# A change to a kernel

A Trainium2 kernel in raw Bass. Each change is traced through the code before it is run; then its result is given, and at the end why.

## The inputs

From the reference program:

~~~python
kernel_name = 'mk_decoder_postln_d2_seqx_r8_881eb0'
~~~

The reference program's inputs, by name, type and shape:

~~~text
x: float32 [4, 512, 128]
ctx_1024: float32 [4, 77, 128]
L0_attn_w_q: float32 [16, 128, 64]
L0_attn_w_k: float32 [16, 128, 64]
L0_attn_w_v: float32 [16, 128, 64]
L0_attn_w_o: float32 [1024, 128]
L0_xattn_wq: float32 [128, 128]
L0_xattn_bq: float32 [128]
L0_xattn_wk: float32 [128, 128]
L0_xattn_bk: float32 [128]
L0_xattn_wv: float32 [128, 128]
L0_xattn_bv: float32 [128]
L0_xattn_wo: float32 [128, 128]
L0_xattn_bo: float32 [128]
L0_ffn_auxfree_bias: float32 [8]
L0_ffn_router_w: float32 [8, 128]
L0_ffn_w1: float32 [8, 128, 128]
L0_ffn_w2: float32 [8, 128, 128]
L1_attn_W_q: float32 [128, 128]
L1_attn_b_q: float32 [128]
L1_attn_W_k: float32 [128, 128]
L1_attn_b_k: float32 [128]
L1_attn_W_v: float32 [128, 128]
L1_attn_b_v: float32 [128]
L1_attn_W_o: float32 [128, 128]
L1_attn_b_o: float32 [128]
L1_xattn_Wq: float32 [128, 1024]
L1_xattn_Wkv: float32 [128, 2048]
L1_xattn_Wo: float32 [1024, 128]
L1_xattn_ln1_w: float32 [128]
L1_xattn_ln1_b: float32 [128]
L1_xattn_ln2_w: float32 [128]
L1_xattn_ln2_b: float32 [128]
L1_ffn_up: float32 [8, 256, 128]
L1_ffn_gate: float32 [8, 256, 128]
L1_ffn_down: float32 [8, 128, 256]
L1_ffn_router: float32 [8, 128]
L1_ffn_w_up_s: float32 [256, 128]
L1_ffn_w_gate_s: float32 [256, 128]
L1_ffn_w_down_s: float32 [128, 256]
~~~

## The kernel

This version passes the check below. Parts that the changes do not touch are left out, as marked.

~~~python
import math
from contextlib import ExitStack
import concourse.bass as bass
from concourse import mybir
F32 = mybir.dt.float32
F32R = mybir.dt.float32r
U32 = mybir.dt.uint32
ALU = mybir.AluOpType
ACT = mybir.ActivationFunctionType
AX = mybir.AxisListType.X
P = 128
BATCH = 4
T = 512
TT = T // P
CTX = 77
HEADS = 16
DH = 64
INNER = HEADS * DH
NC = INNER // P
DB = P // HEADS
EXP = 8
HID = 256
KEYS = T + CTX
KPAD = 592
KPIECE = KPAD // 2
TILES = HEADS * TT
CPAD = CTX + 1
EPS = 1e-5
TH = T // HEADS
def build(nc, a):
    with ExitStack() as ctx:
        def sb(name, shape, dt=F32):
            return ctx.enter_context(nc.sbuf_tensor(name, shape, dt))
        def sem(name):
            return ctx.enter_context(nc.semaphore(name))
        signals = []
        def sig(name):
            signals.append(sem(name))
            return signals[-1]
        def sigs(tag, names):
            return {n: sig(f"{n}_{tag}") for n in names.split()}
        ps = ctx.enter_context(nc.psum_tensor("ps", [P, 8, 512], F32))
        pair = [ps[:, 2 * i:2 * i + 2, :].rearrange("p b c -> p (b c)") for i in range(3)]
        OB, YB = ps[:, 6, :], ps[:, 7, :]
# ... lines 45 to 47 left out
        G = {n: (sb(f"g{n}_h", [P, HEADS, P], F32R), sb(f"g{n}_l", [P, HEADS, P], F32R)) for n in "AE"}
        split_w = {n: (sb(n + "_h", [P, w], F32R), sb(n + "_l", [P, w], F32R)) for n, w in
                   (("wvA", INNER), ("wvE", INNER), ("wqB", P), ("w1C", EXP * P), ("wD", 3 * P))}
        plain_w = {n: sb(n, s) for n, s in
                   (("woA", [P, NC, P]), ("woE", [P, NC, P]), ("wkB", [P, P]), ("wvB", [P, P]), ("woB", [P, P]),
                    ("w2C", [P, EXP, P]), ("woD", [P, P]), ("gateF", [P, EXP + 1, HID]), ("upF", [P, EXP + 1, HID]),
                    ("downF", [P, EXP + 1, 2, P]), ("rC", [P, EXP]), ("rF", [P, EXP]))}
        bqB, bkB, bD, lnE = sb("bqB", [P, 1]), sb("bkB", [P, 1]), sb("bD", [P, 3]), sb("lnE", [P, 4])
        rows_w = {n: sb(n, [P, w]) for n, w in (("bvB", P), ("boB", P), ("boD", P), ("biasC", EXP))}
        x_in, c_in, cz, cT = sb("x_in", [P, TT, P]), sb("c_in", [P, P]), sb("cz", [P, P]), sb("cT", [P, CTX])
        x0, x1, res = sb("x0", [P, TT, P]), sb("x1", [P, TT, P]), sb("res", [P, TT, P])
        keyh, keyl, key32 = sb("keyh", [P, KPAD], F32R), sb("keyl", [P, KPAD], F32R), sb("key32", [P, KPAD])
# ... lines 60 to 66 left out
        v_b = sb("v_b", [CTX, HEADS, DB + 1])
        AW, RW = 13031, 8192
# ... lines 69 to 79 left out
        V = V.rearrange("p (k n) -> p k n", k=5)
        ZT = rest[0:NC - 1] + [res[:].rearrange("p t d -> p (t d)")]
# ... lines 82 to 86 left out
        _, kb_h, kb_l = parts(arena_r, 8 * T, HEADS * CPAD, HEADS * CPAD)
        qb_h, qb_l = ys[0:2]
        kb = [v.rearrange("p (h j) -> p h j", h=HEADS) for v in (kb_h, kb_l)]
        k32, khB, klB = parts(x0[:].rearrange("p t d -> p (t d)"), CTX, CTX, CTX)
# ... lines 91 to 97 left out
        QW = HEADS * P
# ... lines 99 to 103 left out
        q_scratch = [nc.dram_tensor(f"q_scratch{n}", [2, DB, quarters, HEADS, P], F32, kind="Internal").ap()
                     for n, quarters in enumerate((1, 3))]
        k_scratch = [nc.dram_tensor(f"k_scratch{n}", [2, DB, quarters, 4, HEADS, TH], F32, kind="Internal").ap()
# ... lines 107 to 112 left out
        first_in, plain_in, w_hi, w_lo = sem("first_in"), sem("plain_weights_in"), sem("weights_hi"), sem("weights_lo")
# ... lines 114 to 125 left out
        B_ = sigs("B", "kv ksplit kb v q_mm q score sub prob tr pt pv ao aot_mm aot resid proj")
        C_ = sigs("C", "route gin gexp up act down acc")
        D_ = sigs("D", "resid zero qkv qk32 hi lo scratch0 scratch1 qk0 qk1 qk2 qk3 score negmax prob mask dsum rec w v r r_last spread ov proj")
        F_ = sigs("F", "route up silu h down acc")
# ... lines 130 to 143 left out
        PLAIN_IN = 16 * len(plain_loads)
        def head_and_rows(i):
            return 2 * (i // (2 * TT)) + i % 2, i % (2 * TT) // 2
# ... lines 147 to 149 left out
        def _(sp):
            for i in range(2):
                for dst, src in mix_loads[i]:
                    sp.dma_start(dst, src).then_inc(mix_in[i], 16)
            for (dst, src), name in zip(split_loads, split_w):
                sp.dma_start(dst, src).then_inc(split_in[name], 16)
            for dst, src in first_loads:
                sp.dma_start(dst, src).then_inc(first_in, 16)
            for dst, src in plain_loads:
                sp.dma_start(dst, src).then_inc(plain_in, 16)
        @block.gpsimd
        def _(pool):
            nc.gpsimd.memset(neg_half[:], -0.5).then_inc(const_ok, 1)
            nc.gpsimd.memset(euler[:], math.e).then_inc(const_ok, 1)
        @block.tensor
        def _(pe):
            for i, n in enumerate("AE"):
                pe.wait_ge(mix_in[i], 32)
                for h in range(HEADS):
                    pe.matmul(ps[:, 4 * i + h // 4, P * (h % 4):P * (h % 4) + P], raw_qk[2 * i][0:DH, h], raw_qk[2 * i + 1][0:DH, h],
                              start=True, stop=True).then_inc(g_mm, 1)
        @block.scalar
        def _(act):
            for i, n in enumerate("AE"):
                act.wait_ge(g_mm, HEADS * (i + 1))
                nc.scalar.mul(G[n][0][:].rearrange("p (b h) d -> p b (h d)", b=4), ps[:, 4 * i:4 * i + 4, :], DH ** -0.5
                              ).then_inc(g_hi, 1)
            for n, r in zip(split_w, raw):
                act.wait_ge(split_in[n], 16)
                nc.scalar.copy(split_w[n][0][:], r).then_inc(w_hi, 1)
            act.wait_ge(first_in, 16 * len(first_loads))
        @block.vector
        def _(dve):
            nc.vector.memset(key32[:, KEYS:KPAD], 0.0).then_inc(const_ok, 1)
            nc.vector.memset(x1[:], 0.0).then_inc(const_ok, 1)
            for i, n in enumerate("AE"):
                dve.wait_ge(g_hi, i + 1)
                for c in range(4):
                    g = [x[:, 4 * c:4 * c + 4, :].rearrange("p h d -> p (h d)") for x in G[n]]
                    ins = nc.vector.scalar_tensor_tensor(out=g[1], in0=ps[:, 4 * i + c, :], scalar=DH ** -0.5, in1=g[0].bitcast(F32),
                                                 op0=ALU.mult, op1=ALU.subtract)
                ins.then_inc(g_lo, 1)
            for i, ((h, l), r) in enumerate(zip(split_w.values(), raw)):
                dve.wait_ge(w_hi, i + 1)
                nc.vector.tensor_tensor(l[:], r, h[:].bitcast(F32), ALU.subtract).then_inc(w_lo, 1)
            dve.wait_ge(g_lo, 2)
            nc.vector.memset(ps[:, 5, 0:P], 0.0).then_inc(const_ok, 1)
# ... lines 197 to 202 left out
        def _(sp):
            one = bass.ds(b, 1)
            sp.dma_start(a["out"][one].rearrange("o p t d -> (o p) t d"), x1[:]).then_inc(stored, 16)
            for i in range(2):
                sp.wait_ge(D_["hi"] if i == 0 else D_["lo"], 1)
                sp.dma_start(q_scratch[0][i].rearrange("x u c t -> c x u t"), qk_hl[i][:, 0:P]).then_inc(D_["scratch0"], 16)
            for i in range(2):
                sp.wait_ge(D_["hi"] if i == 0 else D_["lo"], 2)
                sp.dma_start(k_scratch[0][i].rearrange("x u e c t -> c x (u e) t"), qk_hl[2 + i][:, 0:P]).then_inc(D_["scratch0"], 16)
            for i in range(2):
                sp.dma_start(q_scratch[1][i].rearrange("x u c t -> c x u t"), qk_hl[i][:, P:T]).then_inc(D_["scratch1"], 16)
            sp.wait_ge(D_["zero"], 1)
            sp.wait_ge(D_["scratch0"], 16 * 4)
            for u in range(4):
                if u == 1:
                    for i in range(2):
                        sp.dma_start(k_scratch[1][i].rearrange("x u e c t -> c x (u e) t"), qk_hl[2 + i][:, P:T]
                                     ).then_inc(D_["scratch1"], 16)
                    sp.wait_ge(D_["scratch1"], 16 * 4)
                if u >= 2:
                    sp.wait_ge(D_["score"], 4 * (u - 1))
                part, at = min(u, 1), max(u - 1, 0)
                for n in range(2):
                    rows = slice(2 * DB * n, 2 * DB * n + 2 * DB)
                    sp.dma_start(qk_parts[u % 2][rows].bitcast(F32), q_scratch[part][:, :, at].rearrange("r x c t -> (r x) (c t)")
                                 ).then_inc(D_[f"qk{u}"], 16)
                    src = k_scratch[part][n, :, at].rearrange("x e c t -> x (e c t)")[None].to_broadcast([2, DB, QW])
                    sp.dma_start(qk_parts[2 + u % 2][rows].bitcast(F32), src).then_inc(D_[f"qk{u}"], 16)
            sp.wait_ge(xn_ok, 7)
            for dst, src in batch_inputs(one):
                sp.dma_start(dst, src).then_inc(loaded, 16)
            sp.wait_ge(loaded, 64)
            sp.wait_ge(stored, 16)
        @block.gpsimd
        def _(pool):
            def inverse_root(b, k, rows=P, n=TT):
                pool.wait_ge(var_ok, k + 1)
                nc.gpsimd.tensor_tensor(rstd[0:rows, 0:n], veps[0:rows, 0:n], neg_half[0:rows, 0:n], ALU.pow).then_inc(rstd_ok, 1)
            inverse_root(b, 0, CTX, 1)
            pool.wait_ge(B_["ksplit"], 1)
            for x, src in zip(kb, (khB, klB)):
                ins = nc.gpsimd.tensor_tensor(x[:, :, 0:CTX], src[:, None, :].to_broadcast([P, HEADS, CTX]),
                                              head_mask[:][:, :, None].to_broadcast([P, HEADS, CTX]), ALU.mult)
            ins.then_inc(B_["kb"], 1)
            inverse_root(b, 1)
            pool.wait_ge(xn_ok, 2)
            nc.gpsimd.tensor_tensor(xb.rearrange("p (t d) -> p t d", t=TT), x0[:], rows_w["boB"][:][:, None, :].to_broadcast([P, TT, P]),
                                    ALU.add).then_inc(B_["resid"], 1)
            inverse_root(b, 2)
            pool.wait_ge(C_["gin"], 1)
            nc.gpsimd.tensor_tensor(gl[:], euler[:], gl[:], ALU.pow).then_inc(C_["gexp"], 1)
            pool.wait_ge(xn_ok, 3)
            nc.gpsimd.memset(arena_r[:].bitcast(F32), 0.0).then_inc(D_["zero"], 1)
            inverse_root(b, 3)
            pool.wait_ge(xn_ok, 4)
            nc.gpsimd.tensor_tensor(xd.rearrange("p (t d) -> p t d", t=TT), x0[:],
                                    rows_w["boD"][:][:, None, :].to_broadcast([P, TT, P]), ALU.add).then_inc(D_["resid"], 1)
            for e in range(HEADS):
                pool.wait_ge(D_["prob"], 4 * e + 4)
                if e >= 1:
                    pool.wait_ge(D_["dsum"], e)
                v = ex[e % 2].rearrange("p (i k) -> p i k", k=640)[:, :, 0:P]
                nc.gpsimd.tensor_tensor(dg, v, ident[:, None, :].to_broadcast([P, 4, P]), ALU.mult).then_inc(D_["mask"], 1)
                if e % 4 == 0 and e > 0:
                    u = e // 4 - 1
                    c = slice(16 * u, 16 * u + 16)
                    pool.wait_ge(D_["rec"], u + 1)
                    nc.gpsimd.tensor_tensor(diag[:, c], diag[:, c], rec[:, c], ALU.mult).then_inc(D_["w"], 1)
                    pool.wait_ge(D_["w"], u + 1)
                    nc.gpsimd.tensor_tensor(*weights_spread(u), ALU.mult).then_inc(D_["r"], 1)
            inverse_root(b, 4)
            inverse_root(b, 5)
            inverse_root(b, 6)
            inverse_root(b, 7)
        @block.tensor
        def _(pe):
            def mm(out, lhsT, rhs, start=True, stop=True):
                return pe.matmul(out, lhsT, rhs, start=start, stop=stop, skip_group_check=True)
            def mm3(out, lhsT, rhs):
                (lh, ll), (rh, rl) = lhsT, rhs
                mm(out, lh, rh, stop=False)
                mm(out, lh, rl, start=False, stop=False)
                return mm(out, ll, rh, start=False)
            def cols(pieces, at):
                return [p[:, at] for p in pieces]
            XT = (xh, xl)
            tok = [slice(P * t, P * t + P) for t in range(TT)]
            def transpose_x(b, k, src):
                pe.wait_ge(xn_ok, k + 1)
                for t in range(TT):
                    ins = pe.transpose(YB[:, tok[t]], src[:, t], ident[:])
                ins.then_inc(xt_mm, 1)
            def attention(b, s, n, wv, nk, wo, kx):
                pe.wait_ge(xl_ok, kx)
                wv = split_w[wv]
                key = [slice(P * k, P * k + P) for k in range(TT)] + [slice(T, KEYS)]
                rows = [P] * TT + [CTX]
                for g in range(2 * nk):
                    k, half = divmod(g, 2)
                    if g >= 4:
                        pe.wait_ge(s["v_act"] if g % 2 == 0 else s["v_dve"], (g - 4) // 2 + 1)
                    mm3(ps[0:rows[k], g % 4, :], cols((keyh, keyl), key[k]),
                                     cols(wv, slice(512 * half, 512 * half + 512))).then_inc(s["v_mm"], 1)
                def mix_head(h):
                    if h >= 1:
                        pe.wait_ge(s["y_lo"], h)
                    mm3(YB, [g[:, h, :] for g in G[n]], XT).then_inc(s["y_mm"], 1)
                mix_head(0)
                mix_head(1)
                pe.wait_ge(s["v_act"], nk)
                pe.wait_ge(s["v_dve"], nk)
                for i in range(TILES + 6):
                    if i < TILES:
                        h, q = head_and_rows(i)
                        if i % (2 * TT) == 0:
                            pe.wait_ge(s["y_lo"], h + 2)
                        if i >= 2:
                            pe.wait_ge(s["prob"], i - 1)
                        lhsT = (y_h[h % 4][:, tok[q]], y_l[h % 4][:, tok[q]])
                        if nk == TT:
                            ins = mm3(pair[i % 2][:, 0:T], lhsT, XT)
                        else:
                            for w in range(2):
                                at = 512 - KPIECE + w * KPIECE
                                ins = mm3(pair[i % 2][:, at:at + KPIECE], lhsT,
                                          cols((keyh, keyl), slice(w * KPIECE, w * KPIECE + KPIECE)))
                        ins.then_inc(s["score"], 1)
                        if i % (2 * TT) in (0, 3) and h - h % 2 + 2 < HEADS:
                            mix_head(h - h % 2 + (2 if i % (2 * TT) == 0 else 3))
                    if i >= 6:
                        j = (i - 6) // 2 * 2
                        h, q = head_and_rows(j)
                        if i % 2 == 0:
                            pe.wait_ge(s["pt"], j + 2)
                            if q == 0 and h >= 2:
                                pe.wait_ge(s["z"], h // 2)
                        for k in range((nk + 1) // 2) if i % 2 == 0 else range((nk + 1) // 2, nk):
                            for hh in range(2):
                                ins = mm(ps[DH * hh:DH * hh + DH, 6, tok[q]],
                                         V[0:rows[k], k, DH * (h + hh):DH * (h + hh) + DH],
                                         pt[(j + hh) % 4][0:rows[k], k, :], start=k == 0, stop=k == nk - 1)
                        if i % 2 == 1:
                            ins.then_inc(s["pv"], 1)
                    if 3 <= i < TILES + 3:
                        j = i - 3
                        pe.wait_ge(s["norm"], j + 1)
                        if nk == TT:
                            bank = ps[:, 4 + j % 2, :]
                            if j >= 2:
                                pe.wait_ge(s["pt"], j - 1)
                        else:
                            bank = pair[2]
                            if j >= 1:
                                pe.wait_ge(s["pt"], j)
                        for k in range(nk):
                            ins = pe.transpose(bank[0:rows[k], P * k:P * k + P], pr[j % 4][:, key[k]], ident[:])
                        ins.then_inc(s["tr"], 1)
                pe.wait_ge(s["z"], NC)
                pe.wait_ge(plain_in, PLAIN_IN)
                for q in range(TT):
                    for c in range(NC):
                        ins = mm(YB[:, tok[q]], ZT[c][:, tok[q]], plain_w[wo][:, c, :],
                                 start=c == 0, stop=c == NC - 1)
                ins.then_inc(s["proj"], 1)
            def project(b, s, ready, srcT, w, out):
                pe.wait_ge(ready, 1)
                for t in range(TT):
                    ins = mm(out[:, tok[t]], srcT[:, tok[t]], w[:])
                ins.then_inc(s["proj"], 1)
            def small_heads_kv(b):
                mm(ps[:, 4, 0:CTX], plain_w["wkB"][:], cT[:])
                mm(ps[0:CTX, 5, 0:P], cT[:], plain_w["wvB"][:]).then_inc(B_["kv"], 1)
            def small_heads(b):
                s = B_
                pe.wait_ge(xl_ok, 2)
                mm3(ps[:, 7, :], cols(split_w["wqB"], slice(0, P)), XT).then_inc(s["q_mm"], 1)
                pe.wait_ge(s["kb"], 1)
                pe.wait_ge(s["v"], 1)
                pe.wait_ge(s["q"], 1)
                for n in range(2 * TT + 3):
                    if n < 2 * TT:
                        i, half = divmod(n, 2)
                        if n >= 2:
                            pe.wait_ge(s["sub"], n - 1)
                        for g in (2 * half, 2 * half + 1):
                            at = slice(4 * CPAD * g, 4 * CPAD * (g + 1))
                            ins = mm3(ps[:, g, 0:4 * CPAD], (qb_h[:, tok[i]], qb_l[:, tok[i]]), (kb_h[:, at], kb_l[:, at]))
                        ins.then_inc(s["score"], 1)
                    m = n - 2
                    if 0 <= m < 2 * TT:
                        pe.wait_ge(s["prob"], m + 1)
                        for g in range(2):
                            if m >= 1:
                                pe.wait_ge(s["pt"], 2 * m + g - 1)
                            for h in range(4):
                                ins = pe.transpose(ps[0:CTX, 4 + g, P * h:P * h + P], pb[m % 4][:, 4 * g + h, :], ident[:])
                            ins.then_inc(s["tr"], 1)
                    m = n - 3
                    if m >= 0:
                        q, half = divmod(m, 2)
                        pe.wait_ge(s["pt"], 2 * m + 2)
                        if half == 0 and q >= 2:
                            pe.wait_ge(s["ao"], q - 1)
                        for h in range(8):
                            at = (DB + 1) * (8 * half + h)
                            ins = mm(ps[:, 6 + q % 2, at:at + DB + 1], pbt[m % 2][0:CTX, h, :], v_b[:, 8 * half + h, :])
                        ins.then_inc(s["pv"], 1)
                for t in range(TT):
                    pe.wait_ge(s["ao"], t + 1)
                    ins = pe.transpose(ps[:, 0, tok[t]], aoB[:, tok[t]], ident[:])
                ins.then_inc(s["aot_mm"], 1)
                project(b, s, s["aot"], aoT, plain_w["woB"], OB)
            def route(b, s, w):
                for t in range(TT):
                    ins = mm(YB[:, EXP * t:EXP * t + EXP], key32[:, tok[t]], plain_w[w][:])
                ins.then_inc(s["route"], 1)
            def gelu_experts(b):
                s = C_
                pe.wait_ge(x32_ok, 1)
                route(b, s, "rC")
                pe.wait_ge(xl_ok, 3)
                for e in range(EXP + 1):
                    if e < EXP:
                        if e >= 2:
                            pe.wait_ge(s["act"], e - 1)
                        mm3(ps[:, e % 2, :], cols(split_w["w1C"], slice(P * e, P * e + P)), XT).then_inc(s["up"], 1)
                    if e >= 1:
                        d = e - 1
                        pe.wait_ge(s["act"], e)
                        if d >= 4:
                            pe.wait_ge(s["acc"], d - 3)
                        for t in range(TT):
                            ins = mm(ps[:, 2 + d % 4, tok[t]], ht[d % 2][:, 0, tok[t]], plain_w["w2C"][:, d, :])
                        ins.then_inc(s["down"], 1)
            def diagonal_attention(b):
                s = D_
                pe.wait_ge(xl_ok, 4)
                for i in range(3):
                    mm3(ps[:, i, :], cols(split_w["wD"], slice(P * i, P * i + P)), XT).then_inc(s["qkv"], 1)
                for e in range(HEADS):
                    u = e // 4
                    if e % 4 == 0:
                        pe.wait_ge(s[f"qk{u}"], 64)
                    if e == 0:
                        pe.wait_ge(s["v"], 1)
                    if e >= 2:
                        pe.wait_ge(s["prob"], 4 * (e - 1))
                    for i in range(4):
                        ins = mm(ps[:, 4 * (e % 2) + i, :], ks[u % 2][:, e % 4, 4 * i:4 * i + 4, :].rearrange("p c t -> p (c t)"),
                                 qs[u % 2][:, :, TH * (e % 4):TH * (e % 4) + TH])
                    ins.then_inc(s["score"], 1)
                pe.wait_ge(s["prob"], 4 * (HEADS - 1))
                pe.wait_ge(s["r"], 3)
                for u in range(TT):
                    if u == TT - 1:
                        pe.wait_ge(s["r_last"], 1)
                    for i in range(4):
                        ins = mm(ps[:, 0 if u < TT - 1 else 2, tok[u]], spread[:, i, :], rr[:, i, tok[u]], start=i == 0, stop=i == 3)
                    if u >= TT - 2:
                        ins.then_inc(s["spread"], 1)
                for t in range(TT):
                    pe.wait_ge(s["ov"], 1 if t < TT - 1 else 2)
                    ins = mm(ps[:, 1, tok[t]], ovT[:, tok[t]], plain_w["woD"][:])
                ins.then_inc(s["proj"], 1)
            def swiglu_experts(b):
                s = F_
                pe.wait_ge(x32_ok, 2)
                for j in range(2 * EXP + 4):
                    if j == 2:
                        route(b, s, "rF")
                    if j < 2 * EXP + 2:
                        e, c = divmod(j, 2)
                        if j >= 2:
                            pe.wait_ge(s["h"], j - 1)
                        mm(ps[:, 2 * (j % 2), :], plain_w["gateF"][:, e, P * c:P * c + P], key32[:, 0:T])
                        mm(ps[:, 2 * (j % 2) + 1, :], plain_w["upF"][:, e, P * c:P * c + P], key32[:, 0:T]).then_inc(s["up"], 1)
                    if j >= 3 and j % 2 == 1:
                        d = (j - 3) // 2
                        pe.wait_ge(s["h"], 2 * d + 2)
                        if d >= 2:
                            pe.wait_ge(s["acc"], d - 1)
                        for t in range(TT):
                            for c in range(2):
                                ins = mm(ps[:, 4 + d % 2, tok[t]], ht[d % 2][:, c, tok[t]], plain_w["downF"][:, d, c, :],
                                         start=c == 0, stop=c == 1)
                        ins.then_inc(s["down"], 1)
            small_heads_kv(b)
            attention(b, att["A"], "A", "wvA", TT, "woA", 1)
            transpose_x(b, 1, x0)
            small_heads(b)
            transpose_x(b, 2, x1)
            gelu_experts(b)
            transpose_x(b, 3, x0)
            diagonal_attention(b)
            pe.wait_ge(xn_ok, 1)
            pe.transpose(OB[:, 0:CTX], cz[0:CTX, :], ident[0:CTX, 0:CTX]).then_inc(xt_mm, 1)
            transpose_x(b, 5, x0)
            attention(b, att["E"], "E", "wvE", TT + 1, "woE", 5)
            transpose_x(b, 6, x0)
            swiglu_experts(b)
        @block.scalar
        def _(act):
            def x_hi(b, j, src=None):
                if src is None:
                    act.wait_ge(xt_mm, j)
                    nc.scalar.copy(xh, YB).then_inc(xh_ok, 1)
                else:
                    nc.scalar.copy(keyh[:, 0:src.shape[1]], src).then_inc(xh_ok, 1)
            def attention(b, s, nk):
                rows = [P] * TT + [CTX]
                width = T if nk == TT else KEYS
                at = 0 if nk == TT else 512 - KPIECE
                for g in range(0, 2 * nk, 2):
                    k = g // 2
                    act.wait_ge(s["v_mm"], g + 1)
                    nc.scalar.copy(V[0:rows[k], k, 0:512], ps[0:rows[k], g % 4, :]).then_inc(s["v_act"], 1)
                def mix_hi(h):
                    act.wait_ge(s["y_mm"], h + 1)
                    nc.scalar.copy(y_h[h % 4], YB).then_inc(s["y_hi"], 1)
                mix_hi(0)
                mix_hi(1)
                for i in range(TILES + 3):
                    if i < TILES:
                        act.wait_ge(s["negmax"], i + 1)
                        if i >= 4:
                            act.wait_ge(s["tr"], i - 3)
                        nc.scalar.activation(pr[i % 4][:, 0:width], pair[i % 2][:, at:at + width], ACT.Exp,
                                             bias=negm[:, i:i + 1], accum_out=sums[:, i:i + 1]).then_inc(s["prob"], 1)
                    j = i - 3
                    if j >= 0:
                        act.wait_ge(s["tr"], j + 1)
                        if j >= 4:
                            act.wait_ge(s["pv"], (j - 4) // 2 + 1)
                        src = ps[:, 4 + j % 2, :] if nk == TT else pair[2][:, 0:P * nk]
                        nc.scalar.copy(ptf[j % 4][:, 0:P * nk], src).then_inc(s["pt"], 1)
                    h = i // (2 * TT) * 2 + 2
                    if i % (2 * TT) in (0, 3) and h < HEADS:
                        mix_hi(h if i % (2 * TT) == 0 else h + 1)
# ... lines 541 to 543 left out
            for n in range(2 * TT + 2):
                if n < 2 * TT:
                    act.wait_ge(s["sub"], n + 1)
                    nc.scalar.activation(pb[n % 4], pb[n % 4], ACT.Exp).then_inc(s["prob"], 1)
                m = n - 2
                if m >= 0:
                    if m >= 2:
                        act.wait_ge(s["pv"], m - 1)
                    for g in range(2):
                        act.wait_ge(s["tr"], 2 * m + g + 1)
                        nc.scalar.copy(pbtf[m % 2][0:CTX, 4 * P * g:4 * P * g + 4 * P], ps[0:CTX, 4 + g, :]).then_inc(s["pt"], 1)
            act.wait_ge(s["aot_mm"], 1)
            nc.scalar.copy(aoT, ps[:, 0, :]).then_inc(s["aot"], 1)
            act.wait_ge(x32_ok, 1)
            x_hi(b, 2, key32[:, 0:T])
            s = C_
            for e in range(EXP):
                act.wait_ge(s["up"], e + 1)
                if e >= 2:
                    act.wait_ge(s["down"], e - 1)
                nc.scalar.activation(ht[e % 2][:, 0, :], ps[:, e % 2, :], ACT.Gelu).then_inc(s["act"], 1)
            x_hi(b, 3)
            s = D_
            for i, src in enumerate((qd, kd)):
                act.wait_ge(s["qk32"], i + 1)
                nc.scalar.copy(qk_hl[2 * i].bitcast(F32R), src).then_inc(s["hi"], 1)
            for e in range(HEADS):
                act.wait_ge(s["negmax"], e + 1)
                if e >= 2:
                    act.wait_ge(s["mask"], e - 1)
                for i in range(4):
                    c = 4 * e + i
                    nc.scalar.activation(ex[e % 2][:, T * i:T * i + T], ps[:, 4 * (e % 2) + i, :], ACT.Exp,
                                                      bias=negm[:, c:c + 1], accum_out=sums[:, c:c + 1]).then_inc(s["prob"], 1)
            act.wait_ge(key_ok, 1)
            x_hi(b, 4, key32[:])
            attention(b, att["E"], TT + 1)
            s = F_
            for j in range(2 * EXP + 2):
                act.wait_ge(s["up"], j + 1)
                if j >= 2:
                    act.wait_ge(s["h"], j - 1)
                nc.scalar.activation(silu[j % 2], ps[:, 2 * (j % 2), :], ACT.Silu).then_inc(s["silu"], 1)
        @block.vector
        def _(dve):
            v = nc.vector
            steps = [0]
            def link(ins):
                steps[0] += 1
                ins.then_inc(vstep, 1)
                dve.wait_ge(vstep, steps[0])
            def over(t, shape, axis):
                at = [slice(None)] * t.ndim
                at.insert(axis, None)
                return t[tuple(at)].to_broadcast(shape)
            def norm(b, k, src, dst, rows=P, n=TT):
                for t in range(n):
                    ins = v.bn_stats(stats[0:rows, t, :], src[0:rows, t, :])
                link(ins)
                for t in range(n):
                    ins = v.bn_aggr(mv[0:rows, t, :], stats[0:rows, t, :])
                link(ins)
                v.tensor_scalar(veps[0:rows, 0:n], mv[0:rows, 0:n, 1], EPS, None, ALU.add).then_inc(var_ok, 1)
                dve.wait_ge(rstd_ok, k + 1)
                if k == 2:
                    dve.wait_ge(stored, 16)
                for t in range(n):
                    ins = v.tensor_scalar(dst[0:rows, t, :], src[0:rows, t, :], mv[0:rows, t, 0:1], rstd[0:rows, t:t + 1],
                                          ALU.subtract, ALU.mult)
                return ins.then_inc(xn_ok, 1)
            def x_copy(b, k):
                dve.wait_ge(xt_mm, k)
                v.tensor_copy(key32[:, 0:T], YB).then_inc(x32_ok, 1)
            def x_lo(b, j, src=None, width=T):
                dve.wait_ge(xh_ok, j)
                v.tensor_tensor(keyl[:, 0:width], YB if src is None else src, keyh[:, 0:width].bitcast(F32),
                                         ALU.subtract).then_inc(xl_ok, 1)
            def attention(b, s, nk):
                rows = [P] * TT + [CTX]
                width = T if nk == TT else KEYS
                at = 0 if nk == TT else 512 - KPIECE
                for g in range(1, 2 * nk, 2):
                    k = g // 2
                    dve.wait_ge(s["v_mm"], g + 1)
                    v.tensor_copy(V[0:rows[k], k, 512:1024], ps[0:rows[k], g % 4, :]).then_inc(s["v_dve"], 1)
                def mix_lo(h):
                    dve.wait_ge(s["y_hi"], h + 1)
                    v.tensor_tensor(y_l[h % 4], YB, y_h[h % 4].bitcast(F32), ALU.subtract).then_inc(s["y_lo"], 1)
                mix_lo(0)
                mix_lo(1)
                for i in range(TILES + 6):
                    if i < TILES:
                        dve.wait_ge(s["score"], i + 1)
                        v.tensor_reduce(negm[:, i:i + 1], pair[i % 2][:, at:at + width], AX, ALU.max,
                                        negate=True).then_inc(s["negmax"], 1)
                    if i >= 2 * TT + 5 and i % (2 * TT) == 5:
                        c = i // (2 * TT) - 1
                        dve.wait_ge(s["pv"], TT * (c + 1))
                        v.tensor_copy(ZT[c], OB).then_inc(s["z"], 1)
                    if 1 <= i <= TILES:
                        j = i - 1
                        dve.wait_ge(s["prob"], j + 1)
                        link(v.reciprocal(rec[:, j:j + 1], sums[:, j:j + 1]))
                        v.tensor_scalar(pr[j % 4][:, 0:width], pr[j % 4][:, 0:width], rec[:, j:j + 1], None, ALU.mult
                                        ).then_inc(s["norm"], 1)
                        h = i // (2 * TT) * 2 + 2
                        if i % (2 * TT) in (1, 4) and h < HEADS:
                            mix_lo(h if i % (2 * TT) == 1 else h + 1)
                dve.wait_ge(s["proj"], 1)
            tiles = lambda t: t.rearrange("p (t d) -> p t d", t=TT)
            def small_heads_kv(b):
                s = B_
                dve.wait_ge(s["kv"], 1)
                for x in kb:
                    v.memset(x.bitcast(F32)[:, :, CTX:CPAD], 0.0)
                v.memset(v_b[:, :, DB:DB + 1], 1.0)
                link(v.tensor_scalar(k32, ps[:, 4, 0:CTX], bkB[:, 0:1], None, ALU.add))
                link(v.tensor_copy(khB.bitcast(F32R), k32))
                v.tensor_tensor(klB.bitcast(F32R), k32, khB, ALU.subtract).then_inc(s["ksplit"], 1)
                v.tensor_tensor(v_b[:, :, 0:DB], ps[0:CTX, 5, 0:P].rearrange("p (h d) -> p h d", h=HEADS),
                                rows_w["bvB"][0:CTX].rearrange("p (h d) -> p h d", h=HEADS), ALU.add).then_inc(s["v"], 1)
            def small_heads(b):
                s = B_
                dve.wait_ge(s["q_mm"], 1)
                link(v.tensor_scalar(q32, YB, bqB[:, 0:1], DB ** -0.5, ALU.add, ALU.mult))
                link(v.tensor_copy(qb_h, q32))
                v.tensor_tensor(qb_l, q32, qb_h.bitcast(F32), ALU.subtract).then_inc(s["q"], 1)
                for n in range(2 * TT + 4):
                    if n < 2 * TT:
                        half = n % 2
                        S = ps[:, 2 * half:2 * half + 2, 0:4 * CPAD].rearrange("p b (h j) -> p b h j", h=4)[:, :, :, 0:CTX]
                        m = negm[:, 8 * n:8 * n + 8].rearrange("p (b h) -> p b h", b=2)
                        dve.wait_ge(s["score"], n + 1)
                        link(v.tensor_reduce(m, S, AX, ALU.max))
                        if n >= 4:
                            dve.wait_ge(s["tr"], 2 * (n - 4) + 2)
                        v.tensor_tensor(pb[n % 4].rearrange("p (b h) j -> p b h j", b=2), S,
                                        over(m, [P, 2, 4, CTX], 3), ALU.subtract).then_inc(s["sub"], 1)
                    if n >= 5 and n % 2 == 1:
                        q = (n - 5) // 2
                        c = slice(HEADS * q, HEADS * q + HEADS)
                        dve.wait_ge(s["pv"], 2 * q + 2)
                        o = ps[:, 6 + q % 2, 0:HEADS * (DB + 1)].rearrange("p (h d) -> p h d", h=HEADS)
                        link(v.reciprocal(rec[:, c], o[:, :, DB]))
                        v.tensor_tensor(aoB[:, P * q:P * q + P].rearrange("p (h d) -> p h d", h=HEADS), o[:, :, 0:DB],
                                        over(rec[:, c], [P, HEADS, DB], 2), ALU.mult).then_inc(s["ao"], 1)
                dve.wait_ge(s["proj"], 1)
            def pick(b, scores):
# ... lines 692 to 698 left out
            def one_hot(dst, n):
                return v.tensor_tensor(dst[:], over(expert_no[:], [P, TT, EXP], 1),
                                       idxf[:, :, n:n + 1].to_broadcast([P, TT, EXP]), ALU.is_equal)
            def accumulate(b, s, e, x, bank, weighted=True):
                dve.wait_ge(s["down"], e + 1)
                if e >= 1:
# ... lines 705 to 714 left out
            def gelu_experts(b):
                s = C_
                dve.wait_ge(s["route"], 1)
                logits = YB[:, 0:TT * EXP].rearrange("p (t e) -> p t e", t=TT)
                v.tensor_copy(lg[:], logits)
                link(v.tensor_tensor(biased[:], logits, over(rows_w["biasC"][:], [P, TT, EXP], 1), ALU.add))
                pick(b, biased)
                one_hot(oh1, 0)
                link(one_hot(oh2, 1))
                for n, oh in enumerate((oh1, oh2)):
                    link(v.tensor_tensor(tmp[:], lg[:], oh[:], ALU.mult))
                    link(v.tensor_reduce(gl[:, :, n:n + 1], tmp[:], AX, ALU.add))
                link(v.tensor_reduce(gm[:], gl[:], AX, ALU.max))
                v.tensor_tensor(gl[:], gl[:], over(gm[:], [P, TT, 2], 2), ALU.subtract).then_inc(s["gin"], 1)
                dve.wait_ge(s["gexp"], 1)
                link(v.tensor_reduce(gs[:], gl[:], AX, ALU.add))
                link(v.reciprocal(gr[:], gs[:]))
                link(v.tensor_tensor(gl[:], gl[:], over(gr[:], [P, TT, 2], 2), ALU.mult))
                v.tensor_tensor(comb[:], oh1[:], gl[:, :, 0:1].to_broadcast([P, TT, EXP]), ALU.mult)
                link(v.tensor_tensor(tmp[:], oh2[:], gl[:, :, 1:2].to_broadcast([P, TT, EXP]), ALU.mult))
                link(v.tensor_tensor(comb[:], comb[:], tmp[:], ALU.add))
                for e in range(EXP):
                    accumulate(b, s, e, x1, 2 + e % 4)
                dve.wait_ge(s["acc"], EXP)
            def diagonal_attention(b):
                s = D_
                for i, dst in enumerate((qd, kd)):
                    dve.wait_ge(s["qkv"], i + 1)
                    v.tensor_scalar(dst, ps[:, i, :], bD[:, i:i + 1], P ** -0.5, ALU.add, ALU.mult).then_inc(s["qk32"], 1)
                for i, src in enumerate((qd, kd)):
                    dve.wait_ge(s["hi"], i + 1)
                    v.tensor_tensor(qk_hl[2 * i + 1].bitcast(F32R), src, qk_hl[2 * i], ALU.subtract).then_inc(s["lo"], 1)
                dve.wait_ge(s["qkv"], 3)
                v.tensor_scalar(vT, ps[:, 2, :], bD[:, 2:3], None, ALU.add).then_inc(s["v"], 1)
                for e in range(HEADS + 1):
                    if e < HEADS:
                        dve.wait_ge(s["score"], e + 1)
                        v.tensor_reduce(negm[:, 4 * e:4 * e + 4], ps[:, 4 * (e % 2):4 * (e % 2) + 4, :], AX,
                                                       ALU.max, negate=True).then_inc(s["negmax"], 1)
                    if e >= 1:
                        dve.wait_ge(s["mask"], e)
                        v.tensor_reduce(diag[:, 4 * e - 4:4 * e], dg, AX, ALU.add).then_inc(s["dsum"], 1)
                    if e >= 1 and e % 4 == 0:
                        c = slice(4 * e - 16, 4 * e)
                        v.reciprocal(rec[:, c], sums[:, c]).then_inc(s["rec"], 1)
                dve.wait_ge(s["rec"], 4)
                link(v.tensor_tensor(diag[:, c], diag[:, c], rec[:, c], ALU.mult))
                v.tensor_tensor(*weights_spread(TT - 1), ALU.mult).then_inc(s["r_last"], 1)
                for u, (bank, at) in enumerate(((0, slice(0, T - P)), (2, slice(T - P, T)))):
                    dve.wait_ge(s["spread"], u + 1)
                    v.tensor_tensor(ovT[:, at], ps[:, bank, at], vT[:, at], ALU.mult).then_inc(s["ov"], 1)
                dve.wait_ge(s["proj"], 1)
            def swiglu_experts(b):
                s = F_
                for j in range(2 * EXP + 2):
                    e, c = divmod(j, 2)
                    if j == 2:
                        dve.wait_ge(s["route"], 1)
                        link(v.tensor_copy(lg[:], YB[:, 0:TT * EXP].rearrange("p (t e) -> p t e", t=TT)))
                        pick(b, lg)
                        link(one_hot(comb, 0))
                    dve.wait_ge(s["silu"], j + 1)
                    if e >= 2 and c == 0:
                        dve.wait_ge(s["down"], e - 1)
                    v.tensor_tensor(ht[e % 2][:, c, :], ps[:, 2 * (j % 2) + 1, :], silu[j % 2], ALU.mult).then_inc(s["h"], 1)
                    if c == 1 and e >= 1:
                        accumulate(b, s, e - 1, x0, 4 + (e - 1) % 2)
                accumulate(b, s, EXP, x0, 4 + EXP % 2, weighted=False)
                dve.wait_ge(s["acc"], EXP + 1)
            link(v.tensor_copy(xh, xT_in))
            v.tensor_tensor(xl, xT_in, xh.bitcast(F32), ALU.subtract).then_inc(xl_ok, 1)
            norm(b, 0, c_in[:].rearrange("p (o d) -> p o d", o=1), cz[:].rearrange("p (o d) -> p o d", o=1), CTX, 1)
            small_heads_kv(b)
            attention(b, att["A"], TT)
            link(v.scalar_tensor_tensor(out=res[:], in0=x_in[:], scalar=2.0, in1=tiles(YB), op0=ALU.mult, op1=ALU.add))
            norm(b, 1, res, x0)
            x_lo(b, 1)
            small_heads(b)
            dve.wait_ge(B_["resid"], 1)
            link(v.tensor_tensor(res[:], tiles(OB), tiles(xb), ALU.add))
            norm(b, 2, res, x1)
            x_copy(b, 2)
            x_lo(b, 2, key32[:, 0:T])
            gelu_experts(b)
            norm(b, 3, res, x0)
            x_lo(b, 3)
            diagonal_attention(b)
# ... lines 802 to 808 left out
            dve.wait_ge(xt_mm, 5)
            v.tensor_scalar(key32[:, 0:T], YB, lnE[:, 2:3], lnE[:, 3:4], ALU.mult, ALU.add).then_inc(key_ok, 1)
            x_lo(b, 4, key32[:], KPAD)
            attention(b, att["E"], TT + 1)
# ... lines 813 to 822 left out
        loop.close()
        nc.sync.dma_start(a["out"][0], x1[:]).then_inc(last_stored, 16)
        nc.sync.wait_ge(last_stored, 16)
def kernel(**inputs):
# ... lines 827 to 832 left out
    def by_head(w):
        return w.transpose(2, 1, 0)
    def out_proj(w):
        return w.reshape(NC, P, P).transpose(1, 0, 2)
    wkv = x["L1_xattn_Wkv"]
    part, col = np.arange(P), np.arange(P)
    after = [1, 2, 3, 0]
# ... lines 840 to 842 left out
    arrays = {
# ... lines 844 to 848 left out
        "expert_no": np.tile(np.arange(EXP, dtype=f32), (P, 1)),
# ... lines 850 to 868 left out
    aps = {k: nc.dram_tensor(k + "_dram", v.shape, mybir.dt.from_np(v.dtype), kind="ExternalInput").ap()
           for k, v in arrays.items()}
    aps["out"] = nc.dram_tensor("out_dram", (BATCH, P, TT, P), F32, kind="ExternalOutput").ap()
# ... lines 872 to 876 left out
~~~

## The check

Each version is built for the chip and then run in the instruction-level simulator with its race detector on. The run must end, and the outputs must be finite and agree with the reference within bounds. A version can fail by a data race, a semaphore race, a deadlock, NaN or inf, wrong values, a read of memory that it has not written, or a refusal by the build. The simulator fills memory that was never written with NaN and refuses most reads of bytes that still belong to an earlier tile.

## Change 1, to the kernel above

~~~diff
--- before.py
+++ after.py
@@ -297,25 +297,31 @@
                 wv = split_w[wv]
                 key = [slice(P * k, P * k + P) for k in range(TT)] + [slice(T, KEYS)]
                 rows = [P] * TT + [CTX]
-                for g in range(2 * nk):
-                    k, half = divmod(g, 2)
-                    if g >= 4:
-                        pe.wait_ge(s["v_act"] if g % 2 == 0 else s["v_dve"], (g - 4) // 2 + 1)
-                    mm3(ps[0:rows[k], g % 4, :], cols((keyh, keyl), key[k]),
-                                     cols(wv, slice(512 * half, 512 * half + 512))).then_inc(s["v_mm"], 1)
                 def mix_head(h):
                     if h >= 1:
                         pe.wait_ge(s["y_lo"], h)
                     mm3(YB, [g[:, h, :] for g in G[n]], XT).then_inc(s["y_mm"], 1)
+                def project_chunk(c):
+                    for q in range(TT):
+                        ins = mm(YB[:, tok[q]], ZT[c][:, tok[q]], plain_w[wo][:, c, :], start=c == 0, stop=c == NC - 1)
+                    return ins
                 mix_head(0)
-                mix_head(1)
-                pe.wait_ge(s["v_act"], nk)
-                pe.wait_ge(s["v_dve"], nk)
+                for g in range(2 * nk):
+                    k, half = divmod(g, 2)
+                    if g == 4:
+                        mix_head(1)
+                    if g >= 4:
+                        pe.wait_ge(s["v_act"] if g % 2 == 0 else s["v_dve"], (g - 4) // 2 + 1)
+                    mm3(ps[0:rows[k], 2 + g % 4, :], cols((keyh, keyl), key[k]),
+                                     cols(wv, slice(512 * half, 512 * half + 512))).then_inc(s["v_mm"], 1)
                 for i in range(TILES + 6):
                     if i < TILES:
                         h, q = head_and_rows(i)
                         if i % (2 * TT) == 0:
                             pe.wait_ge(s["y_lo"], h + 2)
+                        if i == 1:
+                            pe.wait_ge(s["v_act"], nk)
+                            pe.wait_ge(s["v_dve"], nk)
                         if i >= 2:
                             pe.wait_ge(s["prob"], i - 1)
                         lhsT = (y_h[h % 4][:, tok[q]], y_l[h % 4][:, tok[q]])
@@ -329,6 +335,12 @@
                         ins.then_inc(s["score"], 1)
                         if i % (2 * TT) in (0, 3) and h - h % 2 + 2 < HEADS:
                             mix_head(h - h % 2 + (2 if i % (2 * TT) == 0 else 3))
+                    if i >= TILES:
+                        if i == TILES:
+                            pe.wait_ge(plain_in, PLAIN_IN)
+                        pe.wait_ge(s["z"], i - TILES + 2)
+                        for c in (0, 1) if i == TILES else (i - TILES + 1,):
+                            project_chunk(c)
                     if i >= 6:
                         j = (i - 6) // 2 * 2
                         h, q = head_and_rows(j)
@@ -358,11 +370,7 @@
                             ins = pe.transpose(bank[0:rows[k], P * k:P * k + P], pr[j % 4][:, key[k]], ident[:])
                         ins.then_inc(s["tr"], 1)
                 pe.wait_ge(s["z"], NC)
-                pe.wait_ge(plain_in, PLAIN_IN)
-                for q in range(TT):
-                    for c in range(NC):
-                        ins = mm(YB[:, tok[q]], ZT[c][:, tok[q]], plain_w[wo][:, c, :],
-                                 start=c == 0, stop=c == NC - 1)
+                ins = project_chunk(NC - 1)
                 ins.then_inc(s["proj"], 1)
             def project(b, s, ready, srcT, w, out):
                 pe.wait_ge(ready, 1)
@@ -512,15 +520,16 @@
                 rows = [P] * TT + [CTX]
                 width = T if nk == TT else KEYS
                 at = 0 if nk == TT else 512 - KPIECE
-                for g in range(0, 2 * nk, 2):
-                    k = g // 2
-                    act.wait_ge(s["v_mm"], g + 1)
-                    nc.scalar.copy(V[0:rows[k], k, 0:512], ps[0:rows[k], g % 4, :]).then_inc(s["v_act"], 1)
                 def mix_hi(h):
                     act.wait_ge(s["y_mm"], h + 1)
                     nc.scalar.copy(y_h[h % 4], YB).then_inc(s["y_hi"], 1)
                 mix_hi(0)
-                mix_hi(1)
+                for g in range(0, 2 * nk, 2):
+                    k = g // 2
+                    if g == 4:
+                        mix_hi(1)
+                    act.wait_ge(s["v_mm"], g + 1)
+                    nc.scalar.copy(V[0:rows[k], k, 0:512], ps[0:rows[k], 2 + g % 4, :]).then_inc(s["v_act"], 1)
                 for i in range(TILES + 3):
                     if i < TILES:
                         act.wait_ge(s["negmax"], i + 1)
@@ -622,15 +631,16 @@
                 rows = [P] * TT + [CTX]
                 width = T if nk == TT else KEYS
                 at = 0 if nk == TT else 512 - KPIECE
-                for g in range(1, 2 * nk, 2):
-                    k = g // 2
-                    dve.wait_ge(s["v_mm"], g + 1)
-                    v.tensor_copy(V[0:rows[k], k, 512:1024], ps[0:rows[k], g % 4, :]).then_inc(s["v_dve"], 1)
                 def mix_lo(h):
                     dve.wait_ge(s["y_hi"], h + 1)
                     v.tensor_tensor(y_l[h % 4], YB, y_h[h % 4].bitcast(F32), ALU.subtract).then_inc(s["y_lo"], 1)
                 mix_lo(0)
-                mix_lo(1)
+                for g in range(1, 2 * nk, 2):
+                    k = g // 2
+                    if g == 5:
+                        mix_lo(1)
+                    dve.wait_ge(s["v_mm"], g + 1)
+                    v.tensor_copy(V[0:rows[k], k, 512:1024], ps[0:rows[k], 2 + g % 4, :]).then_inc(s["v_dve"], 1)
                 for i in range(TILES + 6):
                     if i < TILES:
                         dve.wait_ge(s["score"], i + 1)
~~~

### Trace

1. The diff, hunk by hunk.
 - PE `attention`, top: the value projection moves from banks 0-3 to banks 2-5 (`ps[..., 2 + g % 4, :]`). `mix_head(0)` now comes before it and `mix_head(1)` at g == 4. `project_chunk` is new, writing `YB` (bank 7). The `v_act`/`v_dve` waits move to i == 1.
 - PE, tail: chunks 0..6 of the output projection run at i = 64..69, gated by `z` and `plain_in`.
 - PE, end: only chunk 7 is left after `z >= NC`; it increments `proj`.
 - ACT: `mix_hi(0)` first, `mix_hi(1)` at g == 4, copies read bank 2 + g % 4.
 - DVE: `mix_lo(0)` first, `mix_lo(1)` at g == 5, copies read bank 2 + g % 4.

2. Waiting order in the head, with nk = 4. PE issues mix 0 (`y_mm` 1), then g = 0..3 with no wait, then `mix_head(1)` waiting `y_lo >= 1`. ACT runs mix_hi(0), giving `y_hi` 1; DVE mix_lo(0) gives `y_lo` 1. ACT then copies g = 0 and 2 (`v_act` 2) and enters mix_hi(1), which needs `y_mm` 2. PE supplies it at g == 4, needing only `y_lo` 1. DVE copies g = 1, 3, then mix_lo(1) needs `y_hi` 2. PE at g = 4 waits `v_act >= 1`, at g = 7 `v_dve >= 2`. For nk = 5, g = 8 waits `v_act >= 3` and g = 9 `v_dve >= 3`; both come from earlier trips. No cycle here.

3. New banks against the score tiles. i = 0 writes `pair[0]`, banks 0 and 1, which V no longer uses. i = 1 writes `pair[1]`, banks 2 and 3, after `v_act >= nk` and `v_dve >= nk`. Transposes into banks 4 and 5 start at i = 3, later on the same queue. These overlaps are ordered.

4. New banks against what stood in them before attention. Does anything still use banks 4 and 5 when attention A starts? PE runs `small_heads_kv(b)` directly before it: `mm(ps[:, 4, 0:CTX], ...)` and `mm(ps[0:CTX, 5, 0:P], ...).then_inc(B_["kv"], 1)`. The readers are on DVE: `link(v.tensor_scalar(k32, ps[:, 4, 0:CTX], ...))` and the `v_b` add from `ps[0:CTX, 5, 0:P]`.

5. What holds PE back from g = 2 (bank 4) and g = 3 (bank 5) until those reads finish? PE's printed waits after the two `kv` matmuls are `pe.wait_ge(xl_ok, kx)` with kx = 1, none in `mix_head(0)` (the wait is under `h >= 1`), and none for g = 0..3. The `xl_ok` increment 1 comes from `v.tensor_tensor(xl, xT_in, ...)`, which DVE issues before `norm(b, 0, ...)` and before `small_heads_kv(b)`. It therefore says nothing about the reads. DVE next waits in `norm` for `rstd_ok >= 1` from GpSimd, then for `kv`, then does memsets and linked steps. In that time PE may write bank 4 with a full 512-column V product.

6. Could another wait order it indirectly? The first PE wait on a DVE event after the reads is `y_lo >= 1`, in `mix_head(1)` at g == 4, and mix_lo(0) follows small_heads_kv in DVE's order. That is two trips too late. The replaced code wrote V into banks 0-3 and reached banks 4 and 5 only by the transposes, after `y_lo` and `norm` waits, so the ordering existed there. Now the write of bank 4 at g = 2 and the DVE read of bank 4 are unordered, and likewise bank 5 at g = 3. The Trainium skill's PSUM page states that a TensorE write and a VectorE read in one bank × quadrant at once raise a collision, and that the hardware does not arbitrate. The accesses also overlap in bytes: columns 0..76 of bank 4, and columns 0..127 of rows 0..76 of bank 5.

7. Attention E for the same hazard. `diagonal_attention` ends with PE waiting `ov`, and bank 4-7 scores were consumed before `prob >= 60`; the last element's are in banks 4-7 (e = 15 is odd). Their readers, `negmax` and `prob` for e = 15, precede `r_last` (through `mask` 16 and `diag` before the last spread), which PE waits. That closes for E; the defect belongs to A.

8. The tail's chunks. At i = 64 PE waits `plain_in`, then `z >= 2`; DVE raises `z` 2 at i = 21. At i = 69 it waits `z >= 7`, raised at DVE i = 61; `z` 8 arises at DVE i = 69 from `pv >= 32`, which PE emits at i = 69. No block. `YB`'s last mix reads were covered by `y_lo >= 16` at i = 56.

9. Does the accumulation survive the new loop order? `project_chunk(0)` issues q = 0, 1, 2, 3, each with start=True, into columns 128q of bank 7. The Trainium skill's PSUM page says that such a first matmul clears the written bits over the whole 2 KiB bank for the quadrants it writes. After q = 3 only columns 384..511 have bits set. `project_chunk(1)` at q = 0 with start=False then finds clear bits and overwrites, losing chunk 0 for q = 0..2. The removed nest had q outside and c inside, so each group closed before the next start. `skip_group_check=True` keeps the group check from objecting. This gives finite wrong sums in three of four token tiles, in both attentions.

10. Ranking. The accumulation fault is certain but only shows in values at the end of attention A. The unordered access to banks 4 and 5 is met earlier, at the second and third V products of the first batch, and a race detector needs no unlucky timing for it, since no semaphore chain joins the two. DVE's wait on GpSimd for `rstd` even makes a late read likely. The forecast is a data race on PSUM, with wrong values behind it.

Verdict before the run: it fails with a data race (chance of passing: 2 in 100).

### Result

The version failed with a data race.

~~~text
PsumBankConflict: PSUM bank conflict (core 0): DVE READ(ps) and the earlier PE WRITE(ps) both use PSUM bank 4, partitions 0-31, and nothing orders them: the earlier instruction is PE instruction #46 and engine DVE is only synchronized with PE instructions through #34.
Prior Instruction I-362 :  PE Matmult out=[dt.float32@ps_set+2048:[[4096, 128], [1, 512]]] in=[dt.float32r@wvA_h_set:[[1024, 128], [1, 512]], dt.float32r@keyl_set+128:[[592, 128], [1, 128]]] start_tensor_calc=False stop_tensor_calc=True tile_size=(128, 128) tile_position=(0, 0)  update:S[v_mm_A]++1
Current Instruction I-4519 : DVE TensorScalarPtr out=[dt.float32@x0_set:[[512, 128], [1, 77]]] in=[dt.float32@ps_set+2048:[[4096, 128], [1, 77]], dt.float32@bkB_set:[[1, 128], [1, 1]]] op0=AluOpType.add reverse0=False op1=AluOpType.bypass reverse1=False apply_transpose=False is_tensor_scalar_addr=False is_scalar_tensor_tensor=False is_tensor_tensor_scan=False negate_second_output=False  update:S[vector_step]++1
~~~

## Trying a fix

Steps 4 to 6 hold: PE #46 is the last product of `g == 2`, DVE's `k32` read knows only #34, the second `kv` matmul. `y_lo >= 1` must precede `g == 2`, which also covers bank 5. Step 9's `start` flags need mending too.

~~~diff
--- before.py
+++ after.py
@@ -304,10 +304,10 @@
                 def project_chunk(c):
                     for q in range(TT):
-                        ins = mm(YB[:, tok[q]], ZT[c][:, tok[q]], plain_w[wo][:, c, :], start=c == 0, stop=c == NC - 1)
+                        ins = mm(YB[:, tok[q]], ZT[c][:, tok[q]], plain_w[wo][:, c, :], start=c == 0 and q == 0, stop=c == NC - 1)
                     return ins
                 mix_head(0)
                 for g in range(2 * nk):
                     k, half = divmod(g, 2)
-                    if g == 4:
+                    if g == 2:
                         mix_head(1)
                     if g >= 4:
~~~

`mix_lo(0)` follows both `kv` reads on DVE and needs only the first mix, so the earlier wait orders banks 4 and 5 without a cycle. One `start` clears the bits of bank 7; the other token tiles then overwrite in chunk 0 and add afterwards. The remaining risks are a simulator that clears less than the bank and an ordering that rests on left-out lines. Chance of passing: 86 in 100.

The patched version passed the check.

The run confirms that both hunks pass together; neither was tested alone, and the patched version was not run on a chip. The patch cures both faults. It gives up issuing g = 2 and 3 before `y_lo >= 1`, in attention E too. "`y_lo >= 1` must precede" is too strong: `pe.wait_ge(B_["v"], 1)` before g = 2 in attention A would order the reads. "needs only the first mix" leaves out ACT's `y_hi` and, ahead in DVE's queue, `rstd_ok` and `kv`.

## Why change 1 failed

The rule comes from the message and the Trainium skill's PSUM page: two engines in one bank × quadrant at once collide, unarbitrated. In the passing kernel, V used banks 0-3, and banks 4 and 5 were first rewritten by transposes, after `y_lo` waits. A chip would be harmed when the accesses overlap, and a V write landing first would replace the `kv` result (reasoned; no version was run on a chip).

The trace in hindsight. The forecast was right. Step 5 decided it, by finding that `xl_ok` says nothing about the `kv` reads; step 6 dated the first covering wait to g == 4.

Step 10 is false in "at the second and third V products of the first batch": g = 2 and g = 3 are the third and fourth. Its "makes a late read likely" was a guess about timing; in the simulated run the read did come late, since the message names the PE write as the earlier access.

The second fault, that of step 9, was never shown by a run: the check stopped at the race, and the patched version mends both. It follows from the PSUM page. Step 3 overstates the score tiles of attention A: with `nk == TT` the output `pair[i % 2][:, 0:T]` is 512 columns, one bank, so i = 0 writes only bank 0 and i = 1 only bank 2; both banks of a pair are written only in attention E. The ordering that step 3 finds is not affected.

The patched version kept the lines that steps 7 and 8 weigh, apart from the earlier second mix and the start flag, and passed, which agrees with those steps.

To carry over. When a change moves a matmul's output to other PSUM banks, list which other engines still read or write those banks, and find the wait before the new write, on the writing engine, that can pass only after their last access. When it swaps the nest of an accumulation within one bank, check where each start clears the bits.
